# A change to a kernel

A Trainium2 kernel in Tile for eight cores. Each change is traced through the code before it is run; then its result is given, and at the end why.

## The inputs

From the reference program:

~~~python
kernel_name = 'mk_cond_resid_d2_seqx_r4_b4075b'
~~~

The reference program's inputs, by name, type and shape, before any split over the cores:

~~~text
x: bfloat16 [64, 64, 256]
cond_1024: bfloat16 [64, 256]
L0_cond_weight: bfloat16 [512, 512]
L0_cond_bias: bfloat16 [512]
L1_cond_gate_w: bfloat16 [768, 4]
L1_cond_gate_b: bfloat16 [4]
L1_cond_time_w: bfloat16 [256, 8]
L1_cond_time_b: bfloat16 [8]
L1_cond_ew1: bfloat16 [4, 256, 1024]
L1_cond_eb1: bfloat16 [4, 1024]
L1_cond_ew2: bfloat16 [4, 1024, 256]
L1_cond_eb2: bfloat16 [4, 256]
L1_cond_sw1: bfloat16 [256, 1024]
L1_cond_sb1: bfloat16 [1024]
L1_cond_sw2: bfloat16 [1024, 256]
L1_cond_sb2: bfloat16 [256]
~~~

## The kernel

This version passes the check below. Lines that stand in the diff are not repeated here, as marked.

~~~python
# ... lines 1 to 4 stand in the diff
F32 = mybir.dt.float32
# ... lines 6 to 101 stand in the diff
        nc.gpsimd.dma_start(out=tw[:], in_=ins["L1_cond_time_w"][:, :].rearrange("(k p) e -> p k e", p=128))
# ... lines 103 to 349 stand in the diff
~~~

## The check

Each version is built for the chip and then run in the instruction-level simulator with its race detector on. The run must end, and the outputs must be finite and agree with the reference within bounds. A version can fail by a data race, a semaphore race, a deadlock, NaN or inf, wrong values, a read of memory that it has not written, or a refusal by the build. The simulator fills memory that was never written with NaN and refuses most reads of bytes that still belong to an earlier tile. Tile gives a tile its slot at its first write; tiles of one tag take their slots in the order in which the code first writes them, while other ready work may be reordered; a deadlock over slots is found when the kernel is built.

## Change 1, to the kernel above

~~~diff
--- before.py
+++ after.py
@@ -1,4 +1,5 @@
 import numpy as np
+from contextlib import ExitStack
 import concourse.bass as bass
 from concourse import mybir
 BF = mybir.dt.bfloat16
@@ -6,96 +7,65 @@
 ALU = mybir.AluOpType
 ACT = mybir.ActivationFunctionType
 ENG = mybir.EngineType
+AX = mybir.AxisListType
 TB = 8
 T = 64
 U = 256
 E = 4
-GROUPS = [(0, 16), (16, 32), (32, 48), (48, 56), (56, 64)]
 HEAD = 21
+GROUPS = [(0, 11), (11, 21), (21, 32), (32, 42), (42, 49), (49, 56), (56, 64)]
+WINDOW = 560.0
+def live(g):
+    t0, t1 = GROUPS[g]
+    region = 0 if t1 <= HEAD else 1 if t1 <= 2 * HEAD else 2
+    return [[0, 1, 3], [0, 2, 3], [0, 1, 2, 3]][region], region
 def input_shard_spec():
     ax = ("core_a", "core_b", "hbm")
     return {"x": (ax, None, None), "cond_1024": (ax, None)}
-def group_experts(g):
-    t0, t1 = GROUPS[g]
-    res = []
-    for e in range(E):
-        lo, hi = {1: (HEAD, 2 * HEAD), 2: (0, HEAD)}.get(e, (0, 0))
-        dead = max(0, min(t1, hi) - max(t0, lo))
-        res.append("none" if dead == t1 - t0 else "all" if dead == 0 else "part")
-    return res
-def consts():
-    ng = len(GROUPS)
-    ident = np.eye(128, dtype=np.float32)
-    same = (np.arange(128)[:, None] % TB == np.arange(128)[None, :] % TB).astype(np.float32)
-    coef = np.zeros((128, ng, 12), np.float32)
-    mask = np.zeros((128, ng, E), np.float32)
-    for g, (t0, t1) in enumerate(GROUPS):
-        for p in range((t1 - t0) * TB):
-            t = t0 + p // TB
-            wrist = HEAD <= t < 2 * HEAD
-            head = t < HEAD
-            coef[p, g, 0:4] = 1.0 / 64
-            coef[p, g, 4:8] = 0.0 if wrist else 1.0 / 43
-            coef[p, g, 8:12] = 0.0 if head else 1.0 / 43
-            mask[p, g, :] = 1.0
-            mask[p, g, 1] = 0.0 if wrist else 1.0
-            mask[p, g, 2] = 0.0 if head else 1.0
-    return ident, same, coef, mask
 def kernel(tc, ins, outs):
     nc = tc.nc
     out = outs[0]
     ng = len(GROUPS)
-    ident_np, same_np, coef_np, mask_np = consts()
-    c_ident = nc.inline_tensor(ident_np, name="c_ident")
-    c_same = nc.inline_tensor(same_np, name="c_same")
-    c_coef = nc.inline_tensor(coef_np.reshape(128, -1), name="c_coef")
-    c_mask = nc.inline_tensor(mask_np.reshape(128, -1), name="c_mask")
-    from contextlib import ExitStack
     with ExitStack() as es:
         cp = es.enter_context(tc.sbuf_pool(name="const", bufs=1))
         wk = es.enter_context(tc.sbuf_pool(name="work", bufs=2))
-        yp = es.enter_context(tc.sbuf_pool(name="ys", bufs=1))
+        x = ins["x"]
+        xtok = cp.tile([128, 4, U], BF, name="xtok")
+        w0 = cp.tile([128, 4, 512], BF, name="w0")
+        w0d = ins["L0_cond_weight"][:, :].rearrange("(k p) n -> p k n", p=128)
+        h0 = cp.tile([128, U], BF, name="h0")
+        brow = cp.tile([128, 512], BF, name="brow")
+        rows = cp.tile([128, 128], BF, name="rows")
+        def load_x(g, eng):
+            eng.dma_start(out=xtok[:, g, :], in_=x[:, 16 * g:16 * g + 16, :].rearrange("b t u -> t b u"))
+        nc.sync.dma_start(out=w0[:, 2:4, :], in_=w0d[:, 2:4, :])
+        load_x(0, nc.scalar)
+        nc.sync.dma_start(out=w0[:, 0:2, :], in_=w0d[:, 0:2, :])
+        nc.vector.memset(h0[:], 0.0)
+        nc.scalar.dma_start(out=h0[0:TB, :], in_=ins["cond_1024"][:, :])
+        nc.vector.memset(brow[:], 0.0)
+        nc.vector.memset(brow[0:1, 0:256], 1.0)
+        nc.scalar.dma_start(out=brow[1:2, :], in_=ins["L0_cond_bias"][None, :])
         nc.scalar.preload_act_table_set("gelu_apprx_tanh_and_others")
         ident = cp.tile([128, 128], BF, name="ident")
-        nc.gpsimd.dma_start(out=ident[:], in_=c_ident[:, :])
-        xtok = cp.tile([128, 4, U], BF, name="xtok")
-        x = ins["x"]
-        for g in range(4):
-            eng = [nc.sync, nc.scalar][g % 2]
-            for tl in range(16):
-                pass
-            eng.dma_start(out=xtok[:, g, :], in_=x[:, 16 * g:16 * g + 16, :].rearrange("b t u -> t b u"))
-        h0 = cp.tile([TB, U], BF, name="h0")
-        nc.sync.dma_start(out=h0[:], in_=ins["cond_1024"][:, :])
-        w0 = cp.tile([128, 4, 512], BF, name="w0")
-        w0d = ins["L0_cond_weight"][:, :].rearrange("(k p) n -> p k n", p=128)
-        nc.sync.dma_start(out=w0[:, 0:2, :], in_=w0d[:, 0:2, :])
-        nc.scalar.dma_start(out=w0[:, 2:4, :], in_=w0d[:, 2:4, :])
-        brow = cp.tile([128, 512], BF, name="brow")
-        nc.vector.memset(brow[:], 0.0)
-        ones = cp.tile([128, 256], BF, name="ones")
-        nc.vector.memset(ones[:], 1.0)
-        nc.vector.memset(brow[0:1, 0:256], 1.0)
-        nc.sync.dma_start(out=brow[1:2, :], in_=ins["L0_cond_bias"][None, :])
-        eb1r = cp.tile([40, 128], BF, name="eb1r")
-        nc.sync.dma_start(out=eb1r[0:32, :], in_=ins["L1_cond_eb1"][:, :].rearrange("e (c p) -> (e c) p", p=128))
-        nc.sync.dma_start(out=eb1r[32:40, :], in_=ins["L1_cond_sb1"][:].rearrange("(c p) -> c p", p=128))
+        nc.gpsimd.memset(ident[:], 1.0)
+        nc.gpsimd.affine_select(out=ident[:], in_=ident[:], compare_op=ALU.is_equal, fill=0.0, base=0,
+                                pattern=[[-1, 128]], channel_multiplier=1)
+        ones = cp.tile([128, 384], BF, name="ones")
+        nc.gpsimd.memset(ones[:], 1.0)
+        for g in range(1, 4):
+            load_x(g, nc.sync)
+        nc.vector.memset(rows[:], 0.0)
+        nc.sync.dma_start(out=rows[0:32, :], in_=ins["L1_cond_eb1"][:, :].rearrange("e (c p) -> (e c) p", p=128))
+        nc.sync.dma_start(out=rows[32:40, :], in_=ins["L1_cond_sb1"][:].rearrange("(c p) -> c p", p=128))
+        nc.sync.dma_start(out=rows[40:48, :], in_=ins["L1_cond_eb2"][:, :].rearrange("e (c p) -> (e c) p", p=128))
+        nc.sync.dma_start(out=rows[48:50, :], in_=ins["L1_cond_sb2"][:].rearrange("(c p) -> c p", p=128))
         w1 = [cp.tile([128, 2, 1024], BF, name=f"w1_{e}") for e in range(5)]
         w2 = [cp.tile([128, 8, U], BF, name=f"w2_{e}") for e in range(5)]
-        def wsrc(e):
-            if e == 4:
-                return ins["L1_cond_sw1"][:, :], ins["L1_cond_sw2"][:, :]
-            return ins["L1_cond_ew1"][e, :, :], ins["L1_cond_ew2"][e, :, :]
         for e in (4, 0, 1, 3, 2):
-            a, b = wsrc(e)
+            a, b = (ins["L1_cond_sw1"][:, :], ins["L1_cond_sw2"][:, :]) if e == 4 else (ins["L1_cond_ew1"][e, :, :], ins["L1_cond_ew2"][e, :, :])
             nc.sync.dma_start(out=w1[e][:], in_=a.rearrange("(k p) n -> p k n", p=128))
             nc.sync.dma_start(out=w2[e][:], in_=b.rearrange("(k p) n -> p k n", p=128))
-        same = cp.tile([128, 128], BF, name="same")
-        nc.gpsimd.dma_start(out=same[:], in_=c_same[:, :])
-        coef = cp.tile([128, ng, 12], F32, name="coef")
-        nc.gpsimd.dma_start(out=coef[:].rearrange("p g c -> p (g c)"), in_=c_coef[:, :])
-        maskt = cp.tile([128, ng, E], F32, name="maskt")
-        nc.gpsimd.dma_start(out=maskt[:].rearrange("p g c -> p (g c)"), in_=c_mask[:, :])
         gw = cp.tile([128, 6, E], BF, name="gw")
         nc.gpsimd.dma_start(out=gw[:], in_=ins["L1_cond_gate_w"][:, :].rearrange("(a p) e -> p a e", p=128))
         tw = cp.tile([128, 2, 8], BF, name="tw")
@@ -103,247 +73,313 @@
         gb = cp.tile([128, 12], BF, name="gb")
         nc.gpsimd.dma_start(out=gb[:, 0:4], in_=ins["L1_cond_gate_b"][None, :].broadcast_to([128, 4]))
         nc.gpsimd.dma_start(out=gb[:, 4:12], in_=ins["L1_cond_time_b"][None, :].broadcast_to([128, 8]))
-        eb2 = cp.tile([128, 5, U], BF, name="eb2")
-        nc.gpsimd.dma_start(out=eb2[:, 0:4, :], in_=ins["L1_cond_eb2"][None, :, :].broadcast_to([128, 4, U]))
-        nc.gpsimd.dma_start(out=eb2[:, 4, :], in_=ins["L1_cond_sb2"][None, :].broadcast_to([128, U]))
         xT = cp.tile([128, 2, T * TB], BF, name="xT")
-        eb1T = cp.tile([128, 40], F32, name="eb1T")
         hT0 = cp.tile([128, 2, TB], BF, name="hT0")
-        with tc.psum_pool(name="pt", bufs=2) as pt:
-            for g in range(4):
-                p = pt.tile([128, 2, 128], BF, name="px")
-                for k in range(2):
-                    nc.tensor.transpose(p[:, k, :], xtok[:, g, k * 128:(k + 1) * 128], ident[:])
-                nc.vector.tensor_copy(xT[:, :, g * 128:(g + 1) * 128], p[:])
-            p = pt.tile([128, 2, TB], BF, name="px")
+        eb2T = cp.tile([128, 10], F32, name="eb2T")
+        D0 = [[cp.tile([128, 8, 4], F32, name=f"d0_{q}{i}") for i in range(2)] for q in range(2)]
+        D1 = [cp.tile([128, 16, 4], F32, name=f"d1_{i}") for i in range(2)]
+        hist = cp.tile([128, T, 16, 4], BF, name="hist")
+        x1T = [cp.tile([128, 2, (t1 - t0) * TB], BF, name=f"x1T{g}") for g, (t0, t1) in enumerate(GROUPS)]
+        base = cp.tile([128, 2, T * TB], BF, name="base")
+        ysb = [cp.tile([128, 2, T * TB], BF, name=f"y{e}") for e in range(E)]
+        prod = [cp.tile([128, 2, T * TB], BF, name=f"pr{e}") for e in range(E)]
+        Sg = [cp.tile([128, 16], F32, name=f"S{r}") for r in range(3)]
+        for q in range(2):
+            for i in range(2):
+                nc.gpsimd.memset(D0[q][i][:, :, 0], 0.0)
+                nc.gpsimd.memset(D0[q][i][:, :, 1], -1.0)
+                nc.gpsimd.memset(D0[q][i][:, :, 3], 1.0)
+        nc.gpsimd.memset(prod[2][:, :, 0:HEAD * TB], 0.0)
+        nc.gpsimd.memset(prod[1][:, :, HEAD * TB:2 * HEAD * TB], 0.0)
+        pR = es.enter_context(tc.psum_pool(name="pR", bufs=1))
+        ps = es.enter_context(tc.psum_pool(name="ps", bufs=2))
+        R = [[pR.tile([128, T, TB], F32, name=f"R{j}{q}") for q in range(2)] for j in range(2)]
+        def xpose(g):
+            p = ps.tile([128, 2, 128], BF, name="l2")
             for k in range(2):
-                nc.tensor.transpose(p[:, k, :], h0[:, k * 128:(k + 1) * 128], ident[0:TB, 0:TB])
-            nc.vector.tensor_copy(hT0[:], p[:])
-            p = pt.tile([128, 40], BF, name="px")
-            nc.tensor.transpose(p[:], eb1r[:], ident[0:40, 0:40])
-            nc.vector.tensor_copy(eb1T[:], p[:])
-        nc.vector.tensor_scalar(out=w0[:, 2:4, :], in0=w0[:, 2:4, :], scalar1=0.5, scalar2=None, op0=ALU.mult)
+                nc.tensor.transpose(p[:, k, :], xtok[:, g, k * 128:(k + 1) * 128], ident[:])
+            nc.vector.tensor_copy(xT[:, :, g * 128:(g + 1) * 128], p[:])
+        p = ps.tile([128, 2, 128], BF, name="l1")
+        for k in range(2):
+            nc.tensor.transpose(p[:, k, :], h0[:, k * 128:(k + 1) * 128], ident[:])
+        nc.vector.tensor_copy(hT0[:], p[:, :, 0:TB])
         H0 = cp.tile([128, 2, TB], BF, name="H0")
         nc.vector.tensor_scalar(out=H0[:], in0=hT0[:], scalar1=2.0, scalar2=None, op0=ALU.mult)
-        hneg = wk.tile([128, 16], F32, name="hneg")
-        nc.vector.tensor_scalar(out=hneg[:], in0=hT0[:].rearrange("p k b -> p (k b)"), scalar1=-1.0, scalar2=None, op0=ALU.mult)
-        ps = es.enter_context(tc.psum_pool(name="ps", bufs=2))
-        pg = es.enter_context(tc.psum_pool(name="pg", bufs=1))
-        GC = [[pg.tile([128, 32, 2, TB], F32, name=f"gc{h}{j}") for j in range(2)] for h in range(2)]
-        for half in range(2):
+        hflat = hT0[:].rearrange("p k b -> p (k b)")
+        nc.vector.tensor_copy(D1[0][:, :, 1:3], hflat[:, :, None].to_broadcast([128, 16, 2]))
+        nc.vector.tensor_scalar(out=w0[:, 2:4, :], in0=w0[:, 2:4, :], scalar1=0.5, scalar2=None, op0=ALU.mult)
+        xpose(0)
+        def pre(j, q, t0, t1, first):
+            o = R[j][q][:, t0:t1, :]
+            col = slice(j * 256 + q * 128, j * 256 + q * 128 + 128)
+            for i, (lhsT, rhs) in enumerate(((w0[:, 0, col], xT[:, 0, t0 * TB:t1 * TB]), (w0[:, 1, col], xT[:, 1, t0 * TB:t1 * TB]),
+                                             (brow[:, col], ones[:, 0:(t1 - t0) * TB]))):
+                nc.tensor.matmul(o, lhsT=lhsT, rhs=rhs, start=first and i == 0, stop=False, skip_group_check=True)
+        for q in range(2):
             for j in range(2):
-                first = True
-                for m in range(2):
-                    col = slice(j * 256 + m * 128, j * 256 + m * 128 + 128)
-                    o = GC[half][j][:, :, m, :]
-                    for lhsT, rhs in ((w0[:, 0, col], xT[:, 0, half * 256:half * 256 + 256]),
-                                      (w0[:, 1, col], xT[:, 1, half * 256:half * 256 + 256]),
-                                      (brow[:, col], ones[:])):
-                        nc.tensor.matmul(o, lhsT=lhsT, rhs=rhs, start=first, stop=False, skip_group_check=True)
-                        first = False
-        th = cp.tile([128, 16], F32, name="th")
-        nc.scalar.activation(out=th[:], in_=hT0[:].rearrange("p k b -> p (k b)"), func=ACT.Tanh, scale=0.5)
-        nc.vector.tensor_scalar(out=th[:], in0=th[:], scalar1=0.5, scalar2=0.5, op0=ALU.mult, op1=ALU.add)
-        silu = cp.tile([128, 2, 16, TB], BF, name="silu")
-        for k in range(2):
-            nc.vector.tensor_tensor(out=silu[:, k, :, :],
-                                    in0=th[:, None, k * TB:(k + 1) * TB].to_broadcast([128, 16, TB]),
-                                    in1=hT0[:, k, None, :].to_broadcast([128, 16, TB]), op=ALU.mult)
-        pm = ps.tile([128, 8], F32, name="l2")
-        for k in range(2):
-            nc.tensor.matmul(pm[:], lhsT=silu[:, k, :, :].rearrange("p t b -> p (t b)"), rhs=tw[:, k, :], start=(k == 0), stop=(k == 1))
-        smod = cp.tile([128, 8], F32, name="smod")
-        nc.vector.tensor_tensor(out=smod[:], in0=pm[:], in1=gb[:, 4:12], op=ALU.add)
-        nc.vector.tensor_scalar(out=smod[:, 0:4], in0=smod[:, 0:4], scalar1=1.0, scalar2=None, op0=ALU.add)
-        gbs = cp.tile([128, 4], F32, name="gbs")
-        nc.vector.tensor_tensor(out=gbs[:], in0=smod[:, 0:4], in1=gb[:, 0:4], op=ALU.mult)
-        nc.vector.tensor_tensor(out=smod[:, 4:8], in0=smod[:, 4:8], in1=gbs[:], op=ALU.add)
-        D0 = [cp.tile([128, 16, 3], F32, name=f"d0_{i}") for i in range(2)]
-        D1 = [cp.tile([128, 16, 3], F32, name=f"d1_{i}") for i in range(2)]
-        for d in D0:
-            nc.vector.memset(d[:, :, 0], 0.0)
-            nc.vector.memset(d[:, :, 2], 1.0)
-        hist = cp.tile([128, T, 16, 3], BF, name="hist")
-        x1T = [cp.tile([128, 2, 128], BF, name=f"x1T{g}") for g in range(ng)]
-        base = [yp.tile([128, U], F32, name=f"base{g}") for g in range(ng)]
-        ysb = [[yp.tile([128, U], BF, name=f"y{g}_{e}") for e in range(E)] for g in range(ng)]
-        gl = [yp.tile([128, 12], F32, name=f"gl{g}") for g in range(ng)]
-        glb = [yp.tile([128, 12], BF, name=f"glb{g}") for g in range(ng)]
-        kinds = [group_experts(g) for g in range(ng)]
-        act_q, dve_q = [], []
-        def ffn_items(g):
+                pre(j, q, 0, 16, True)
+        act_q, dve_q, pe_q = [], [], []
+        clock = [0]
+        held = {"l1": 0, "l2": 0}
+        def ffn(g):
             t0, t1 = GROUPS[g]
             n = (t1 - t0) * TB
-            order = [4] + [e for e in (0, 1, 3, 2) if kinds[g][e] != "none"]
-            items = []
-            hs = {}
-            st = {}
-            def l1(e, half):
-                def go():
-                    if half == 0:
-                        hs[e] = wk.tile([128, 8, 128], BF, name="hs", bufs=3)
-                    p1 = ps.tile([128, 4, 128], F32, name="l1")
-                    for c in range(4):
-                        cc = half * 4 + c
-                        for k in range(2):
-                            nc.tensor.matmul(p1[:, c, 0:n], lhsT=w1[e][:, k, cc * 128:cc * 128 + 128], rhs=x1T[g][:, k, 0:n],
-                                             start=(k == 0), stop=(k == 1))
-                        def gelu(c=c, cc=cc):
-                            nc.scalar.activation(out=hs[e][:, cc, 0:n], in_=p1[:, c, 0:n], func=ACT.Gelu_apprx_tanh,
-                                                 bias=eb1T[:, e * 8 + cc:e * 8 + cc + 1])
-                        act_q.append(gelu)
-                return go
-            def l2(e, c0, c1):
+            cpb = 8 if n <= 64 else 4
+            mm = max(27.0, n / 2.4 + 1)
+            hs, p1, p2, done = {}, {}, {}, {}
+            def l1(e, c0, c1):
                 def go():
                     if c0 == 0:
-                        st[e] = ps.tile([128, 268], F32, name="l2")
-                        if e == 4:
+                        hs[e] = wk.tile([128, 8, 128], BF, name="hs", bufs=3)
+                        done[e] = []
+                    if c0 % cpb == 0:
+                        held["l1"] += 1
+                        p1[e] = ps.tile([128, cpb, n], F32, name="l1")
+                        r0 = e * 8 + c0
+                        nc.tensor.matmul(p1[e][:], lhsT=rows[:], rhs=ident[:, r0:r0 + cpb, None].to_broadcast([128, cpb, n]),
+                                         start=True, stop=False, skip_group_check=True)
+                    pt = p1[e]
+                    for c in range(c0, c1):
+                        for k in range(2):
+                            nc.tensor.matmul(pt[:, c % cpb, :], lhsT=w1[e][:, k, c * 128:c * 128 + 128], rhs=x1T[g][:, k, :],
+                                             start=False, stop=(k == 1), skip_group_check=True)
+                    if c1 % cpb == 0:
+                        b0 = c1 - cpb
+                        def gelu():
+                            held["l1"] -= 1
+                            nc.scalar.activation(out=hs[e][:, b0:b0 + cpb, 0:n], in_=pt[:], func=ACT.Gelu_apprx_tanh)
+                            done[e].append(clock[0])
+                        act_q.append((cpb * n * 0.84 + 55, gelu))
+                return (8 * mm + (cpb * n / 2.4 if c0 % cpb == 0 else 0), lambda: c0 % cpb != 0 or held["l1"] < 2, go)
+            def l2(e, m):
+                def ready():
+                    return len(done.get(e, ())) == 8 // cpb and done[e][-1] < clock[0] and (m == 1 or held["l2"] < 2)
+                def go():
+                    if m == 0:
+                        held["l2"] += 1
+                        p2[e] = ps.tile([128, 2, n], F32, name="l2")
+                    pt = p2[e]
+                    for c in range(8):
+                        nc.tensor.matmul(pt[:, m, :], lhsT=w2[e][:, c, m * 128:m * 128 + 128], rhs=hs[e][:, c, 0:n], start=(c == 0), stop=(c == 7))
+                    if m == 1:
+                        def evac():
+                            held["l2"] -= 1
+                            s = slice(t0 * TB, t1 * TB)
                             for k in range(2):
-                                rhs = ig[:, k, :]
-                                nc.tensor.matmul(st[e][0:n, 0:140] if k == 0 else st[e][0:n, 128:268], lhsT=x1T[g][:, k, 0:n], rhs=rhs,
-                                                 start=(k == 0), stop=False, skip_group_check=True)
-                    p2 = st[e]
-                    o = p2[0:n, 0:280 if False else 256] if e != 4 else None
-                    for c in range(c0, c1):
-                        if e == 4:
-                            for hh in range(2):
-                                nc.tensor.matmul(p2[0:n, hh * 140:hh * 140 + 128], lhsT=hs[e][:, c, 0:n], rhs=w2[e][:, c, hh * 128:hh * 128 + 128],
-                                                 start=False, stop=(c == 7), skip_group_check=True)
-                        else:
-                            nc.tensor.matmul(o, lhsT=hs[e][:, c, 0:n], rhs=w2[e][:, c, :], start=(c == 0), stop=(c == 7))
-                    if c1 == 8:
-                        def evac():
-                            if e == 4:
-                                for hh in range(2):
-                                    nc.vector.tensor_tensor(out=base[g][0:n, hh * 128:hh * 128 + 128], in0=p2[0:n, hh * 140:hh * 140 + 128],
-                                                            in1=eb2[0:n, 4, hh * 128:hh * 128 + 128], op=ALU.add)
-                                nc.vector.tensor_tensor(out=glb[g][0:n, :], in0=p2[0:n, 128:140], in1=coef[0:n, g, :], op=ALU.mult)
-                            else:
-                                nc.vector.tensor_tensor(out=ysb[g][e][0:n, :], in0=p2[0:n, 0:256], in1=eb2[0:n, e, :], op=ALU.add)
+                                if e == 4:
+                                    nc.vector.scalar_tensor_tensor(out=base[:, k, s], in0=pt[:, k, :], scalar=eb2T[:, 8 + k:9 + k], in1=x1T[g][:, k, :],
+                                                                   op0=ALU.add, op1=ALU.add)
+                                else:
+                                    nc.vector.tensor_scalar(out=ysb[e][:, k, s], in0=pt[:, k, :], scalar1=eb2T[:, 2 * e + k:2 * e + k + 1], scalar2=None,
+                                                            op0=ALU.add)
                         dve_q.append(evac)
-                return go
-            prev = None
-            for e in order:
-                items.append([l1(e, 0)] + ([l2(prev, 0, 1)] if prev is not None else []))
-                items.append([l1(e, 1)] + ([l2(prev, 1, 2)] if prev is not None else []))
-                if prev is not None:
-                    items.append([l2(prev, 2, 8)])
-                prev = e
-            items.append([l2(prev, 0, 4)])
-            items.append([l2(prev, 4, 8)])
-            return items
-        ig = cp.tile([128, 2, 140], BF, name="ig")
-        nc.vector.tensor_copy(ig[:, 0, 0:128], ident[:])
-        nc.vector.tensor_copy(ig[:, 0, 128:140].rearrange("p (r e) -> p r e", e=E), gw[:, 0:6:2, :])
-        nc.vector.tensor_copy(ig[:, 1, 12:140], ident[:])
-        nc.vector.tensor_copy(ig[:, 1, 0:12].rearrange("p (r e) -> p r e", e=E), gw[:, 1:6:2, :])
-        pe_q = []
-        def flush(q, n):
-            for _ in range(min(n, len(q))):
-                q.pop(0)()
+                return (8 * mm, ready, go)
+            order = [4] + live(g)[0]
+            res = []
+            for i in range(len(order) + 1):
+                if i < len(order):
+                    res += [l1(order[i], 0, 4), l1(order[i], 4, 8)]
+                if i > 0:
+                    res += [l2(order[i - 1], 0), l2(order[i - 1], 1)]
+            return res
+        def run_pe(budget):
+            while pe_q and budget > 0 and pe_q[0][1]():
+                cost, _, go = pe_q.pop(0)
+                go()
+                budget -= cost
+            return budget
+        def run_act(n_ready, budget):
+            while act_q and n_ready > 0 and budget > 0:
+                cost, go = act_q.pop(0)
+                go()
+                n_ready -= 1
+                budget -= cost
+        def x1_of(g):
+            t0, t1 = GROUPS[g]
+            for k in range(2):
+                nc.vector.scalar_tensor_tensor(out=x1T[g][:, k, :].rearrange("p (t b) -> p t b", b=TB),
+                                               in0=hist[:, t0:t1, k * TB:(k + 1) * TB, 3], scalar=0.5,
+                                               in1=xT[:, k, t0 * TB:t1 * TB].rearrange("p (t b) -> p t b", b=TB),
+                                               op0=ALU.mult, op1=ALU.add)
+        seen = set()
+        def sums(g):
+            r = live(g)[1]
+            dst = Sg[r] if r not in seen else wk.tile([128, 16], F32, name="sg")
+            nc.vector.reduce_sum(dst[:].rearrange("p (k b) -> p k b", b=TB), x1T[g][:].rearrange("p k (t b) -> p k b t", b=TB), axis=AX.X)
+            if r in seen:
+                nc.vector.tensor_tensor(out=Sg[r][:], in0=Sg[r][:], in1=dst[:], op=ALU.add)
+            seen.add(r)
+        smod = cp.tile([128, 8, TB], F32, name="smod")
+        silu = cp.tile([128, 2, TB], BF, name="silu")
+        th = cp.tile([128, 16], F32, name="th")
+        def mod_act():
+            nc.scalar.activation(out=th[:], in_=hflat, func=ACT.Tanh, scale=0.5)
+        def mod_dve():
+            nc.vector.tensor_scalar(out=th[:], in0=th[:], scalar1=0.5, scalar2=0.5, op0=ALU.mult, op1=ALU.add)
+            nc.vector.tensor_tensor(out=silu[:].rearrange("p k b -> p (k b)"), in0=th[:], in1=hflat, op=ALU.mult)
+        def mod_pe():
+            held["l2"] += 1
+            pm = ps.tile([128, 8, TB], F32, name="l2")
+            for j in range(8):
+                for k in range(2):
+                    nc.tensor.matmul(pm[:, j, :], lhsT=tw[:, k, j:j + 1].to_broadcast([128, 128]), rhs=silu[:, k, :], start=(k == 0), stop=(k == 1))
+            def fin():
+                held["l2"] -= 1
+                nc.vector.tensor_tensor(out=smod[:], in0=pm[:], in1=gb[:, 4:12, None].to_broadcast([128, 8, TB]), op=ALU.add)
+                nc.vector.tensor_scalar(out=smod[:, 0:4, :], in0=smod[:, 0:4, :], scalar1=1.0, scalar2=None, op0=ALU.add)
+                g2 = cp.tile([128, 4, TB], F32, name="g2")
+                nc.vector.tensor_tensor(out=g2[:], in0=smod[:, 0:4, :], in1=gb[:, 0:4, None].to_broadcast([128, 4, TB]), op=ALU.mult)
+                nc.vector.tensor_tensor(out=smod[:, 4:8, :], in0=smod[:, 4:8, :], in1=g2[:], op=ALU.add)
+            dve_q.append(fin)
+        def rows_pe():
+            pr = ps.tile([128, 128], BF, name="l2")
+            nc.tensor.transpose(pr[:], rows[:], ident[:])
+            dve_q.append(lambda: nc.vector.tensor_copy(eb2T[:], pr[:, 40:50]))
+        always = lambda: True
+        gend = {t1: g for g, (t0, t1) in enumerate(GROUPS)}
         with tc.manual_schedule(engines={ENG.PE, ENG.Activation, ENG.DVE}):
-            gend = {t1: g for g, (t0, t1) in enumerate(GROUPS)}
             for t in range(T):
-                half, tt = divmod(t, 32)
-                d0, d1 = D0[t % 2], D1[t % 2]
-                for j in range(2):
-                    for m in range(2):
-                        for k in range(2):
-                            if t == 0:
-                                rhs = H0[:, k, :]
-                            else:
-                                rhs = hist[:, t - 1, k * TB:(k + 1) * TB, 2]
-                            col = j * 256 + m * 128
-                            nc.tensor.matmul(GC[half][j][:, tt, m, :], lhsT=w0[:, 2 + k, col:col + 128], rhs=rhs,
+                clock[0] = t
+                par = t % 2
+                for k in range(2):
+                    rhs = H0[:, k, :] if t == 0 else hist[:, t - 1, k * TB:(k + 1) * TB, 3]
+                    for q in range(2):
+                        for j in range(2):
+                            col = j * 256 + q * 128
+                            nc.tensor.matmul(R[j][q][:, t, :], lhsT=w0[:, 2 + k, col:col + 128], rhs=rhs,
                                              start=False, stop=True, skip_group_check=True)
+                for q in range(2):
+                    nc.scalar.activation(out=D0[q][par][:, :, 2], in_=R[0][q][:, t, :], func=ACT.Tanh, scale=0.5)
+                    nc.scalar.activation(out=D1[par][:, q * TB:(q + 1) * TB, 0:4:3].rearrange("p i j -> p j i"),
+                                         in_=R[1][q][:, t, None, :].to_broadcast([128, 2, TB]), func=ACT.Tanh)
+                for q in range(2):
+                    nc.vector.tensor_tensor_scan(out=hist[:, t, q * TB:(q + 1) * TB, :].rearrange("p i j -> p (i j)"),
+                                                 data0=D0[q][par][:].rearrange("p i j -> p (i j)"),
+                                                 data1=D1[par][:, q * TB:(q + 1) * TB, :].rearrange("p i j -> p (i j)"),
+                                                 initial=0.0, op0=ALU.mult, op1=ALU.add)
+                if t + 1 < T:
+                    nc.vector.tensor_scalar(out=D1[1 - par][:, :, 1:3], in0=hist[:, t, :, 3:4].to_broadcast([128, 16, 2]), scalar1=0.5, scalar2=None,
+                                            op0=ALU.mult)
                 na, nd = len(act_q), len(dve_q)
-                if pe_q:
-                    for f in pe_q.pop(0):
-                        f()
-                nc.scalar.activation(out=d0[:, :, 1], in_=GC[half][0][:, tt, :, :].rearrange("p m b -> p (m b)"), func=ACT.Tanh, scale=-0.5)
-                nc.scalar.activation(out=d1[:, :, 0:3:2].rearrange("p i j -> p j i"),
-                                     in_=GC[half][1][:, tt, None, :, :].rearrange("p o m b -> p o (m b)").to_broadcast([128, 2, 16]), func=ACT.Tanh)
-                nc.vector.scalar_tensor_tensor(out=d1[:, :, 1], in0=d0[:, :, 1], scalar=1.0, in1=hneg[:], op0=ALU.subtract, op1=ALU.mult)
-                nc.vector.tensor_tensor_scan(out=hist[:, t, :, :].rearrange("p i j -> p (i j)"), data0=d0[:].rearrange("p i j -> p (i j)"),
-                                             data1=d1[:].rearrange("p i j -> p (i j)"), initial=0.0, op0=ALU.mult, op1=ALU.add)
-                hneg = wk.tile([128, 16], F32, name="hneg")
-                nc.vector.tensor_scalar(out=hneg[:], in0=hist[:, t, :, 2], scalar1=-0.5, scalar2=None, op0=ALU.mult)
-                flush(act_q, min(na, 3))
-                flush(dve_q, nd)
+                if 1 <= t <= 3:
+                    pe_q.append((300.0, always, lambda g=t: xpose(g)))
+                if 6 <= t <= 9:
+                    pe_q.append((480.0, always, lambda j=t % 2, q=(t - 6) // 2: pre(j, q, 16, 64, False)))
+                if t == 2:
+                    act_q.append((100, mod_act))
+                if t == 3:
+                    dve_q.append(mod_dve)
+                if t == 5:
+                    pe_q.append((430.0, always, mod_pe))
+                    pe_q.append((110.0, always, rows_pe))
+                run_pe(WINDOW)
+                run_act(na, 300)
+                for _ in range(nd):
+                    dve_q.pop(0)()
                 if t + 1 in gend:
                     g = gend[t + 1]
-                    t0, t1 = GROUPS[g]
-                    for k in range(2):
-                        nc.vector.scalar_tensor_tensor(out=x1T[g][:, k, 0:(t1 - t0) * TB].rearrange("p (t b) -> p t b", b=TB),
-                                                       in0=hist[:, t0:t1, k * TB:(k + 1) * TB, 2], scalar=0.5,
-                                                       in1=xT[:, k, t0 * TB:t1 * TB].rearrange("p (t b) -> p t b", b=TB),
-                                                       op0=ALU.mult, op1=ALU.add)
-                    pe_q += ffn_items(g)
-        print("left over PE items", len(pe_q), "act", len(act_q))
+                    x1_of(g)
+                    dve_q.append(lambda g=g: sums(g))
+                    pe_q += ffn(g)
+        print("left over PE ns", sum(i[0] for i in pe_q))
+        wv = cp.tile([128, E, TB], BF, name="wv")
+        def gate_pe():
+            ga = cp.tile([128, 3, 16], BF, name="ga")
+            c0 = cp.tile([128, 16], F32, name="c0")
+            nc.vector.tensor_tensor(out=c0[:], in0=Sg[0][:], in1=Sg[1][:], op=ALU.add)
+            nc.vector.tensor_scalar(out=c0[:], in0=c0[:], scalar1=1.0 / 64, scalar2=None, op0=ALU.mult)
+            nc.vector.scalar_tensor_tensor(out=ga[:, 0, :], in0=Sg[2][:], scalar=1.0 / 64, in1=c0[:], op0=ALU.mult, op1=ALU.add)
+            for r in range(2):
+                cr = cp.tile([128, 16], F32, name=f"cr{r}")
+                nc.vector.tensor_tensor(out=cr[:], in0=Sg[2][:], in1=Sg[r][:], op=ALU.add)
+                nc.vector.tensor_scalar(out=ga[:, 1 + r, :], in0=cr[:], scalar1=1.0 / 43, scalar2=None, op0=ALU.mult)
+            pz = ps.tile([128, E, TB], F32, name="l2")
+            for e in range(E):
+                for i in range(6):
+                    r, k = divmod(i, 2)
+                    nc.tensor.matmul(pz[:, e, :], lhsT=gw[:, i, e:e + 1].to_broadcast([128, 128]), rhs=ga[:, r, k * TB:(k + 1) * TB],
+                                     start=(i == 0), stop=(i == 5))
+            return pz
+        def gate_rest(pz):
+            V = nc.vector
+            z = cp.tile([128, E, TB], F32, name="z")
+            V.tensor_tensor(out=z[:], in0=pz[:], in1=smod[:, 0:4, :], op=ALU.mult)
+            V.tensor_tensor(out=z[:], in0=z[:], in1=smod[:, 4:8, :], op=ALU.add)
+            m = cp.tile([128, TB], F32, name="m")
+            V.reduce_max(m[:], z[:].rearrange("p e b -> p b e"), axis=AX.X)
+            d = cp.tile([128, E, TB], F32, name="d")
+            V.tensor_tensor(out=d[:], in0=z[:], in1=m[:, None, :].to_broadcast([128, E, TB]), op=ALU.subtract)
+            q = cp.tile([128, E, TB], F32, name="q")
+            nc.scalar.activation(out=q[:], in_=d[:], func=ACT.Tanh, scale=0.5)
+            rank = cp.tile([128, E, TB], F32, name="rank")
+            gt = cp.tile([128, E, E, TB], F32, name="gt")
+            for e in range(E):
+                if e > 0:
+                    V.tensor_tensor(out=gt[:, e, 0:e, :], in0=z[:, 0:e, :], in1=z[:, e:e + 1, :].to_broadcast([128, e, TB]), op=ALU.is_ge)
+                V.tensor_tensor(out=gt[:, e, e:E, :], in0=z[:, e:E, :], in1=z[:, e:e + 1, :].to_broadcast([128, E - e, TB]), op=ALU.is_gt)
+            V.reduce_sum(rank[:], gt[:].rearrange("p e j b -> p e b j"), axis=AX.X)
+            den = cp.tile([128, E, TB], F32, name="den")
+            V.tensor_scalar(out=den[:], in0=q[:], scalar1=-1.0, scalar2=1.0, op0=ALU.mult, op1=ALU.add)
+            V.reciprocal(den[:], den[:])
+            pr = cp.tile([128, E, TB], F32, name="pr")
+            V.scalar_tensor_tensor(out=pr[:], in0=q[:], scalar=1.0, in1=den[:], op0=ALU.add, op1=ALU.mult)
+            tot = cp.tile([128, TB], F32, name="tot")
+            V.reduce_sum(tot[:], pr[:].rearrange("p e b -> p b e"), axis=AX.X)
+            ws = cp.tile([128, E, TB], F32, name="ws")
+            V.scalar_tensor_tensor(out=ws[:], in0=rank[:], scalar=1.5, in1=pr[:], op0=ALU.is_lt, op1=ALU.mult)
+            s2 = cp.tile([128, TB], F32, name="s2")
+            V.reduce_sum(s2[:], ws[:].rearrange("p e b -> p b e"), axis=AX.X)
+            V.scalar_tensor_tensor(out=s2[:], in0=tot[:], scalar=1e-8, in1=s2[:], op0=ALU.mult, op1=ALU.add)
+            V.reciprocal(s2[:], s2[:])
+            V.tensor_tensor(out=wv[:], in0=ws[:], in1=s2[:, None, :].to_broadcast([128, E, TB]), op=ALU.mult)
+        mine = [cp.tile([128, U], BF, name=f"mine{b}") for b in range(4)]
+        every = [cp.tile([64, 16 * U], BF, name=f"every{b}") for b in range(4)]
+        regions = {0: [(0, 512)], 1: [(0, 168), (336, 512)], 2: [(168, 512)], 3: [(0, 512)]}
+        def products(b):
+            for e in range(E):
+                for lo, hi in regions[e]:
+                    lo, hi = max(lo, b * 128), min(hi, b * 128 + 128)
+                    if lo < hi:
+                        nt = (hi - lo) // TB
+                        v = lambda a: a[:, :, lo:hi].rearrange("p k (t b) -> p k t b", b=TB)
+                        nc.vector.tensor_tensor(out=v(prod[e]), in0=v(ysb[e]), in1=wv[:, e, None, None, :].to_broadcast([128, 2, nt, TB]), op=ALU.mult)
+        def combine(b):
+            po = ps.tile([128, U], F32, name="l2")
+            terms = [base] + prod
+            for k in range(2):
+                for i, a in enumerate(terms):
+                    lhsT = a[:, k, b * 128:(b + 1) * 128]
+                    nc.tensor.matmul(po[:, k * 128:(k + 1) * 128], lhsT=lhsT, rhs=ident[:], start=(i == 0), stop=(i == len(terms) - 1))
+            nc.scalar.copy(mine[b][:], po[:])
         with tc.manual_schedule(engines={ENG.PE}):
-            while pe_q:
-                for f in pe_q.pop(0):
-                    f()
-                flush(act_q, 99)
-                flush(dve_q, 99)
-            plg = ps.tile([128, 4], F32, name="l2")
-            mm = [(g, r) for g in range(ng) for r in range(3)]
-            for i, (g, r) in enumerate(mm):
-                n = (GROUPS[g][1] - GROUPS[g][0]) * TB
-                nc.tensor.matmul(plg[:], lhsT=same[0:n, :], rhs=glb[g][0:n, r * 4:r * 4 + 4], start=(i == 0), stop=(i == len(mm) - 1))
-        z8 = cp.tile([128, 8], F32, name="z8")
-        nc.vector.memset(z8[:], -3.0e38)
-        z = z8[:, 0:4]
-        nc.vector.tensor_tensor(out=z, in0=plg[:], in1=smod[:, 0:4], op=ALU.mult)
-        nc.vector.tensor_tensor(out=z, in0=z, in1=smod[:, 4:8], op=ALU.add)
-        top = cp.tile([128, 8], F32, name="top")
-        nc.vector.max(out=top[:], in_=z8[:])
-        rep = cp.tile([128, 8], F32, name="rep")
-        key = cp.tile([128, 8], F32, name="key")
-        nc.vector.memset(key[:], 3.0e38)
-        nc.vector.tensor_copy(key[:, 0:2], top[:, 0:2])
-        nc.vector.match_replace(out=rep[:], in_to_replace=key[:], in_values=z8[:], imm_value=-3.3e38)
-        sel = cp.tile([128, 4], F32, name="sel")
-        nc.vector.tensor_tensor(out=sel[:], in0=rep[:, 0:4], in1=z, op=ALU.not_equal)
-        d = cp.tile([128, 4], F32, name="d")
-        nc.vector.tensor_scalar(out=d[:], in0=z, scalar1=top[:, 0:1], scalar2=None, op0=ALU.subtract)
-        q = cp.tile([128, 4], F32, name="q")
-        nc.scalar.activation(out=q[:], in_=d[:], func=ACT.Tanh, scale=0.5)
-        den = cp.tile([128, 4], F32, name="den")
-        nc.vector.tensor_scalar(out=den[:], in0=q[:], scalar1=-1.0, scalar2=1.0, op0=ALU.mult, op1=ALU.add)
-        nc.vector.reciprocal(den[:], den[:])
-        pr = cp.tile([128, 4], F32, name="pr")
-        nc.vector.scalar_tensor_tensor(out=pr[:], in0=q[:], scalar=1.0, in1=den[:], op0=ALU.add, op1=ALU.mult)
-        tot = cp.tile([128, 1], F32, name="tot")
-        nc.vector.reduce_sum(tot[:], pr[:], axis=mybir.AxisListType.X)
-        ws = cp.tile([128, 4], F32, name="ws")
-        nc.vector.tensor_tensor(out=ws[:], in0=pr[:], in1=sel[:], op=ALU.mult)
-        s2 = cp.tile([128, 1], F32, name="s2")
-        nc.vector.reduce_sum(s2[:], ws[:], axis=mybir.AxisListType.X)
-        nc.vector.scalar_tensor_tensor(out=s2[:], in0=tot[:], scalar=1e-8, in1=s2[:], op0=ALU.mult, op1=ALU.add)
-        nc.vector.reciprocal(s2[:], s2[:])
-        nc.vector.tensor_scalar(out=ws[:], in0=ws[:], scalar1=s2[:, 0:1], scalar2=None, op0=ALU.mult)
-        wg = cp.tile([128, ng, 4], F32, name="wg")
-        for g in range(ng):
-            nc.vector.tensor_tensor(out=wg[:, g, :], in0=ws[:], in1=maskt[:, g, :], op=ALU.mult)
-        mine = [yp.tile([128, U], BF, name=f"mine{g}") for g in range(ng)]
-        every = [yp.tile([128, 8, U], BF, name=f"every{g}") for g in range(ng)]
-        for g in range(ng):
-            n = (GROUPS[g][1] - GROUPS[g][0]) * TB
-            act = [e for e in range(E) if kinds[g][e] != "none"]
-            for i, e in enumerate(act):
-                o = mine[g] if i == len(act) - 1 else base[g]
-                nc.vector.scalar_tensor_tensor(out=o[0:n, :], in0=ysb[g][e][0:n, :], scalar=wg[0:n, g, e:e + 1], in1=base[g][0:n, :],
-                                               op0=ALU.mult, op1=ALU.add)
-        with tc.collective(replica_groups=[list(range(8))], shared_outs=[e[:] for e in every], sems=ng) as cc:
-            for g in range(ng):
-                n = (GROUPS[g][1] - GROUPS[g][0]) * TB
-                cc.remote_dma_broadcast_einops(every[g][0:n, :, :], mine[g][0:n, :], remote_sem=cc.sems[g], repeat="R p f -> S p R f")
-            for g in range(ng):
-                cc.wait_inc(cc.sems[g], 16, acquire=[every[g][:]])
-        for g in range(ng):
-            t0, t1 = GROUPS[g]
-            n = (t1 - t0) * TB
-            for r in range(8):
-                eng = [nc.sync, nc.scalar][r % 2]
-                eng.dma_start(out=out[r * 8:r * 8 + 8, t0:t1, :].rearrange("b t u -> t b u"), in_=every[g][0:n, r, :])
+            def drain(n):
+                for _ in range(n):
+                    if not pe_q:
+                        break
+                    clock[0] += 1
+                    if pe_q[0][1]():
+                        pe_q.pop(0)[2]()
+                    while act_q:
+                        act_q.pop(0)[1]()
+                    while dve_q:
+                        dve_q.pop(0)()
+            drain(max(0, len(pe_q) - 17))
+            with tc.high_priority():
+                pz = gate_pe()
+                gate_rest(pz)
+            drain(len(pe_q) - 4)
+            for b in range(3):
+                products(b)
+                combine(b)
+            drain(99)
+            products(3)
+            combine(3)
+        with tc.collective(replica_groups=[list(range(8))], shared_outs=[e[:] for e in every], sems=4) as cc:
+            for b in range(4):
+                cc.remote_dma_broadcast_einops(every[b][:], mine[b][:], remote_sem=cc.sems[b], repeat="R (t b) f -> S (R b) (t f)",
+                                               sizes=dict(b=8, t=16))
+            for b in range(4):
+                cc.wait_inc(cc.sems[b], 16, acquire=[every[b][:]])
+        for b in range(4):
+            eng = [nc.sync, nc.scalar][b % 2]
+            eng.dma_start(out=out[:, 16 * b:16 * b + 16, :].rearrange("r t u -> r (t u)"), in_=every[b][:])
~~~

### Trace

1. Hunks in order.
   - Header: `ExitStack` and `AX` move up, seven `GROUPS`, `live(g)`; `consts()` and its inline tensors go.
   - Loads: `h0` is 128 rows, `rows` replaces `eb1r`/`eb2`, `ident` is made on GpSimd, `ones` is 384 wide, and some loads change queue.
   - State: `D0`/`D1`/`hist` have four scan slots. `base`/`ysb`/`prod` are channel-major. `R[j][q]` is four PSUM tiles, and `ps` has tags `l1`, `l2`.
   - Main loop: a split recurrence, timed queues `pe_q`/`act_q`, the untimed `dve_q`, and `held` counters.
   - Tail: new gate, `products`, `combine`, four broadcasts into `every[b]` of `[64, 4096]`, and four stores.

2. Does PSUM fit? `R` is 64·8·4 = 2048 bytes, one bank, four times. `ps` has two tags of two slots, so four more. The total is eight of eight. The largest `l1` tile is `cpb=8, n=64`: 8·64·4 = 2048. With n = 88 or 80, cpb is 4, giving 1408 or 1280; n = 56 gives 1792. All fit. SBUF growth is small against the 208 KiB (the largest items are 40 KiB of weights, 32 KiB of `every`, 16 KiB of `ysb`/`prod`).

3. Are the early bytes written? `h0` is zeroed, then rows 0:8 loaded. `rows` is zeroed, then 0:32, 32:40, 40:48 and 48:50 loaded. `brow` is as before. `ident` starts at ones, and `affine_select` keeps p − j = 0 and fills 0 elsewhere. `D0` slots 0, 1 and 3 are memset, and slot 2 is written by ACT each step. `D1[0]` slots 1:3 come from `hflat`, and slots 0 and 3 from ACT. Nothing is missing at t = 0.

4. Is the four-slot scan the same recurrence? data0 = [0, −1, s, 1] and data1 = [c, h, h, c]. The states are c, then h − c, then s(h − c) + h, then s(h − c) + h + c, which is 2h′ with gate (1+s)/2. The old three slots gave c, −sc + (1+s)h, then that plus c: equal. `D1[1 - par]` takes 0.5·slot 3, and `H0` = 2h meets `w0` halved. The values match.

5. Accumulation bits. `pre(j, q, 0, 16, True)` clears the bank's bits and sets columns 0:128. `pre(..., 16, 64, False)` runs at t = 6, 7, 8, 9 for (j,q) = (0,0), (1,0), (0,1), (1,1). It finds columns 128:512 clear, overwrites, then adds. Could it be late? At t = 6 `pe_q` holds nothing else, since the first FFN is appended after t = 10 and 480 < 560; so all four precede t = 16. `xpose(1..3)` ran at t = 1..3, so `xT` is full. The Trainium skill's PSUM page says that a matmul without `first_mm` overwrites where the bit is clear, and only TensorE changes bits, so the ACT reads between do no harm. Bank sharing between PE and ACT is ordered by the tile dependencies.

6. FFN slots. The bias matmul starts the `l1` bank with `rows[r0+c, p]`, r0 = e·8 + c0, matching eb1 rows 0:32 and sb1 32:40. A new `l1` tile needs `held["l1"] < 2`, and the counter falls only when the gelu reading the older tile has been issued. The third tile's slot is therefore freed by an earlier instruction. `hs` has three slots: gelus come in order e0, e1, e2, e3, with `l2(e0)` issued before `l1(e2)`. No cycle forms. `l2` requires `done[e][-1] < clock[0]`, so every gelu is traced before its reader.

7. Modulation order. `mod_act` is appended at t = 2 and issued at t = 3. `mod_dve` is appended at 3 and issued at 4. `mod_pe` and `rows_pe` run at 5, their evacuations at 6. `eb2T` is thus written before any FFN evacuation, columns 2e + k and 8 + k matching rows 40:50. The two `l2` tiles are freed at t = 6.

8. Could the tail read sums or products too early? After t = 63, `sums(6)` waits in `dve_q`, and `ffn(6)` has added 20 items (five experts, two l1 and two l2 each). `drain(len - 17)` thus loops at least three times, and the first loop flushes `dve_q`, so `Sg[2]` is complete before `gate_pe`. Regions 0, 1, 2 are groups 0–1, 2–3 and 4–6. The 43 divisors fit 21 + 22.

9. `drain(len(pe_q) - 4)`: every loop flushes ACT and DVE and raises the clock, so an item fails to be ready at most at the start of the first drain. About four items remain, the last `l2` calls of group 6. That group is columns 448:512, only block 3. `products(0..2)` read columns below 384, whose evacuations are traced. `drain(99)` then finishes the rest before block 3. `prod[2]` 0:168 and `prod[1]` 168:336 are zeroed, and `regions` covers the remainder.

10. `pz` and `po` also use `l2` without counting in `held`. At `gate_pe` at most one `l2` pair is open, leaving the other slot; at `combine` no pair is open. Each `po` is freed by `nc.scalar.copy`. PE order is fixed, and those releases depend only on earlier PE work.

11. Gate. `rank` counts strictly larger ones, with ties broken by index; `< 1.5` keeps two. (1+q)/(1−q) is exp(d), with d ≤ 0 so 1−q ≥ 1. `ga`, `wv` and `prod` are bf16: a few extra roundings, and a near tie in the ranking could flip a row, though `hist` was bf16 already. All reductions write F32. Each DVE instruction has at most one PSUM tensor input, and SBUF operands start at partition 0.

12. The broadcast `"R (t b) f -> S (R b) (t f)"` turns partitions t·8+b into rows R·8+b. As one DMA it would step partitions outside the leading dim on one side, which the Trainium skill's DMA page says mis-addresses. Does the helper split it, and does one call still total 16 increments? Its body is not printed. The explicit `sizes=dict(b=8, t=16)` fits a helper that handles such a split, but no line closes this. The store then reads `every[b]` row r as (t u), which is consistent.

13. Weighing: no printed line gives a fault. The riskiest access is the regrouping broadcast, unresolved here; after it, bf16 gate ties. The early tail reads are closed by `drain(max(0, len(pe_q) - 17))` and `drain(len(pe_q) - 4)`. The forecast is a pass.

Verdict before the run: it passes the check (chance of passing: 75 in 100).

### Result

The version passed the check.

## Why change 1 passed

A near version deadlocked:

~~~text
concourse.bass_interp.DeadlockException: Deadlock detected!
Tile l1_518 (needed by I-519, InstMatmult from kernel.py::137) is waiting for a slot of tag 'l1' (without tag= or offset=, a tile's tag is its name) of pool 'ps' (bufs=2); all of that tag's slots are held by l1_481, l1_508.
If the tiles on a line above must be live at the same time, raise bufs= for their tag or give some of them another tag.
Core 0, ins I-520, InstMatmult from kernel.py::142 deadlocked waiting for instruction I-519, InstMatmult from kernel.py::137 to start in instruction I-520
[cut]
~~~

From that version to this one (the hunks that bear on the fault; 4 others are left out):

~~~diff
--- before.py
+++ after.py
@@ -121,4 +121,5 @@
         act_q, dve_q, pe_q = [], [], []
         clock = [0]
+        held = {"l1": 0, "l2": 0}
         def ffn(g):
             t0, t1 = GROUPS[g]
@@ -133,4 +134,5 @@
                         done[e] = []
                     if c0 % cpb == 0:
+                        held["l1"] += 1
                         p1[e] = ps.tile([128, cpb, n], F32, name="l1")
                         r0 = e * 8 + c0
@@ -145,13 +147,15 @@
                         b0 = c1 - cpb
                         def gelu():
+                            held["l1"] -= 1
                             nc.scalar.activation(out=hs[e][:, b0:b0 + cpb, 0:n], in_=pt[:], func=ACT.Gelu_apprx_tanh)
                             done[e].append(clock[0])
                         act_q.append((cpb * n * 0.84 + 55, gelu))
-                return (8 * mm + (cpb * n / 2.4 if c0 % cpb == 0 else 0), lambda: True, go)
+                return (8 * mm + (cpb * n / 2.4 if c0 % cpb == 0 else 0), lambda: c0 % cpb != 0 or held["l1"] < 2, go)
             def l2(e, m):
                 def ready():
-                    return len(done.get(e, ())) == 8 // cpb and done[e][-1] < clock[0]
+                    return len(done.get(e, ())) == 8 // cpb and done[e][-1] < clock[0] and (m == 1 or held["l2"] < 2)
                 def go():
                     if m == 0:
+                        held["l2"] += 1
                         p2[e] = ps.tile([128, 2, n], F32, name="l2")
                     pt = p2[e]
~~~

The easiest place to break is tag `l1`, with two slots. For a group of n = 88, `l1` costs about 448, so `WINDOW = 560.0` admits two per step. A gelu costs about 351, so `run_act(na, 300)` issues one per step.

In the near version the readiness test was `lambda: True`. The first FFN step writes tiles A and B, and the next writes C and D before the gelu of A. C can wait for that gelu. D needs B's gelu, which sits on ACT behind the next step's `Tanh` activations. Those need recurrence matmuls queued on PE behind D. PE order is fixed by `tc.manual_schedule`, so this is a cycle.

The message reports an `l1` tile, `l1_518`, waiting while `l1_481` and `l1_508` hold both slots. Their numbers fit D, B and C: `l1_508` and `l1_518` are ten apart, which is one tile and the nine matmuls of an `l1` item. The message does not name the gelu; that leg of the cycle is read from the code. I-520 merely follows I-519.

Here `held["l1"] += 1` at the first write, `held["l1"] -= 1` when the gelu is issued, and `c0 % cpb != 0 or held["l1"] < 2` stop `run_pe` at the head item. PE goes on to the next recurrence, and the slot that a third or later `l1` tile of the FFN needs is released by a gelu already issued. The deciding rule is two slots per tag, from the message (`bufs=2`), with the engine order from the code.

The trace in hindsight. Step 6 decided it: it saw that a third `l1` tile must wait until `held["l1"]` falls with an issued gelu, and so found no slot cycle. It did not spell out the cycle through the next step's `Tanh` that this prevents. The pass settles, for the simulator, the doubts of steps 11 and 12: bf16 gate values stayed within the bounds, and the regrouping broadcast delivered the right rows. Step 12 rested on a helper body that is not printed; its count of 16 agrees with eight senders adding 2 each. Behaviour on a chip was not run.

To carry over. When matmul work is interleaved by budget on a fixed-order engine, compare tiles opened per step with evacuations issued per step, and check that a new tile's slot is freed by an evacuation already issued, not one queued behind later work of the same engine.
